# A change to a kernel

A Trainium2 kernel in Tile for eight cores. Each change is traced through the code before it is run; then its result is given, and at the end why.

## The inputs

From the reference program:

~~~python
kernel_name = 'mk_xattn_seq_d1_seqx_r2_fa052a'
~~~

The reference program's inputs, by name, type and shape, before any split over the cores:

~~~text
x: bfloat16 [16, 512, 640]
ctx_2048: bfloat16 [16, 512, 1024]
L0_xattn_to_q_w: bfloat16 [640, 640]
L0_xattn_to_k_w: bfloat16 [1024, 640]
L0_xattn_to_v_w: bfloat16 [1024, 640]
L0_xattn_to_k_object_w: bfloat16 [1024, 640]
L0_xattn_to_v_object_w: bfloat16 [1024, 640]
L0_xattn_to_k_others_w: bfloat16 [1024, 640]
L0_xattn_to_v_others_w: bfloat16 [1024, 640]
L0_xattn_to_k_ip_w: bfloat16 [1024, 640]
L0_xattn_to_v_ip_w: bfloat16 [1024, 640]
L0_xattn_to_out_w: bfloat16 [640, 640]
L0_xattn_to_out_b: bfloat16 [640]
~~~

## The kernel

This version passes the check below.

~~~python
from contextlib import ExitStack
import concourse.bass as bass
from concourse import mybir
from concourse.libnrt import (
    PhysicalAddress,
    get_dma_mask_from_physical,
    logical_to_physical_core_id,
)
from concourse.masks import make_identity
BF = mybir.dt.bfloat16
F32 = mybir.dt.float32
AF = mybir.ActivationFunctionType
ALU = mybir.AluOpType
AX = mybir.AxisListType
PFX = "L0_xattn_to_"
SCALE = 32.0 ** -0.5
GROUPS = [list(range(8))]
SEGS = [("txt", 0, 77), ("obj", 77, 81), ("oth", 81, 85), ("ip", 85, 512)]
WK = {"txt": PFX + "k_w", "obj": PFX + "k_object_w", "oth": PFX + "k_others_w", "ip": PFX + "k_ip_w"}
WV = {"txt": PFX + "v_w", "obj": PFX + "v_object_w", "oth": PFX + "v_others_w", "ip": PFX + "v_ip_w"}
def input_shard_spec():
    allc = ("core_a", "core_b", "hbm")
    return {"x": (allc, None, None), "ctx_2048": (allc, None, None)}
def send_to_rank0(tc, cc, sem, gather, src, slot_of, store, own=lambda: None):
    for arm in tc.SwitchCoreId([mybir.EngineType.Pool, mybir.EngineType.SP], n=256):
        rank = arm.logical % 8
        first = arm.logical - rank
        node = arm.node_id_4
        me = int(arm) % 128
        zero = logical_to_physical_core_id(first, node, trn_type="TRN2")
        if rank == 0:
            own()
            total = 0
            for r in range(1, 8):
                ps = logical_to_physical_core_id(first + r, node, trn_type="TRN2")
                total += bin(get_dma_mask_from_physical(ps, zero)).count("1")
            cc.wait_inc(sem, total, acquire=[gather])
            store()
        else:
            pa = PhysicalAddress.from_phys(zero, node_id=node)
            cc.remote_dma(
                slot_of(rank), src, remote_sem=sem, pid=pa.pnc, routing_id=pa.rid,
                dma_engine_mask=get_dma_mask_from_physical(me, zero),
            )
def plain_attention(tc, ins, emit_out):
    nc = tc.nc
    x, ctx = ins["x"], ins["ctx_2048"]
    with ExitStack() as st:
        cst = st.enter_context(tc.tile_pool(name="pl_c", bufs=1))
        wp = st.enter_context(tc.tile_pool(name="pl_w", bufs=2))
        io = st.enter_context(tc.tile_pool(name="pl_io", bufs=1))
        wk = st.enter_context(tc.tile_pool(name="pl_t", bufs=2))
        ps = st.enter_context(tc.tile_pool(name="pl_ps", bufs=2, space=bass.MemoryType.PSUM))
        ident = cst.tile([128, 128], BF, name="pl_ident")
        make_identity(nc, ident[:])
        wq = cst.tile([128, 5, 640], BF, name="pl_wq")
        nc.sync.dma_start(out=wq[:], in_=ins[PFX + "q_w"].rearrange("(k p) n -> p k n", p=128))
        wo = cst.tile([128, 5, 640], BF, name="pl_wo")
        nc.sync.dma_start(out=wo[:], in_=ins[PFX + "out_w"].rearrange("(k p) n -> p k n", p=128))
        bias = cst.tile([128, 640], BF, name="pl_bias")
        nc.sync.dma_start(out=bias[:], in_=ins[PFX + "out_b"][:].unsqueeze(0).to_broadcast([128, 640]))
        for b in range(2):
            xs = io.tile([128, 4, 640], BF, name="pl_xs")
            nc.sync.dma_start(out=xs[:], in_=x[b].rearrange("(t p) c -> p t c", p=128))
            cs = io.tile([128, 4, 1024], BF, name="pl_cs")
            nc.sync.dma_start(out=cs[:], in_=ctx[b].rearrange("(t p) c -> p t c", p=128))
            xT = io.tile([128, 5, 512], BF, name="pl_xT")
            cT = io.tile([128, 8, 512], BF, name="pl_cT")
            for dst, srct, n in ((xT, xs, 5), (cT, cs, 8)):
                for k in range(n):
                    for t in range(4):
                        pt = ps.tile([128, 128], BF, name="pl_tp")
                        nc.tensor.transpose(pt[:], srct[:, t, k * 128:(k + 1) * 128], ident[:])
                        nc.vector.tensor_copy(dst[:, k, t * 128:(t + 1) * 128], pt[:])
            QT = io.tile([128, 5, 512], BF, name="pl_QT")
            KT = io.tile([128, 5, 512], BF, name="pl_KT")
            for c in range(5):
                pq = ps.tile([128, 512], F32, name="pl_mm")
                for k in range(5):
                    nc.tensor.matmul(pq[:], wq[:, k, c * 128:(c + 1) * 128], xT[:, k, :], start=(k == 0), stop=(k == 4))
                nc.scalar.copy(QT[:, c, :], pq[:])
            V = io.tile([128, 4, 640], BF, name="pl_V")
            cTm = io.tile([128, 8, 4, 128], BF, name="pl_cTm")
            nc.vector.memset(cTm[:], 0.0)
            for si, (s, lo, hi) in enumerate(SEGS):
                h1 = min(hi, 128)
                nc.vector.tensor_copy(cTm[:, :, si, lo:h1], cT[:, :, lo:h1])
            for s, lo, hi in SEGS:
                w = wp.tile([128, 8, 640], BF, name="pl_wkv")
                nc.sync.dma_start(out=w[:], in_=ins[WK[s]].rearrange("(k p) n -> p k n", p=128))
                for c in range(5):
                    pk = ps.tile([128, 512], F32, name="pl_mm")
                    for k in range(8):
                        nc.tensor.matmul(pk[:, lo:hi], w[:, k, c * 128:(c + 1) * 128], cT[:, k, lo:hi], start=(k == 0), stop=(k == 7))
                    nc.scalar.copy(KT[:, c, lo:hi], pk[:, lo:hi])
            vacc = io.tile([128, 640], F32, name="pl_vacc")
            for si, (s, lo, hi) in enumerate(SEGS):
                w = wp.tile([128, 8, 640], BF, name="pl_wkv")
                nc.sync.dma_start(out=w[:], in_=ins[WV[s]].rearrange("(k p) n -> p k n", p=128))
                for t in range(4 if s == "ip" else 1):
                    for h0 in (0, 320):
                        pv = ps.tile([128, 512], F32, name="pl_mm")
                        for k in range(8):
                            lhs = cTm[:, k, si, :] if t == 0 else cT[:, k, t * 128:(t + 1) * 128]
                            nc.tensor.matmul(pv[:, :320], lhs, w[:, k, h0:h0 + 320], start=(k == 0), stop=(k == 7))
                        if t > 0:
                            nc.vector.tensor_copy(V[:, t, h0:h0 + 320], pv[:, :320])
                        elif si == 0:
                            nc.vector.tensor_copy(vacc[:, h0:h0 + 320], pv[:, :320])
                        elif si < 3:
                            nc.vector.tensor_tensor(vacc[:, h0:h0 + 320], pv[:, :320], vacc[:, h0:h0 + 320], ALU.add)
                        else:
                            nc.vector.tensor_tensor(V[:, 0, h0:h0 + 320], pv[:, :320], vacc[:, h0:h0 + 320], ALU.add)
            for qt in range(4):
                attn = wk.tile([128, 640], BF, name="pl_attn")
                for h in range(20):
                    g, r0 = h // 4, 32 * (h % 4)
                    s_ps = ps.tile([128, 512], F32, name="pl_mm")
                    nc.tensor.matmul(s_ps[:], QT[r0:r0 + 32, g, qt * 128:(qt + 1) * 128], KT[r0:r0 + 32, g, :], start=True, stop=True)
                    m = wk.tile([128, 4], F32, name="pl_m")
                    for si, (s, lo, hi) in enumerate(SEGS):
                        nc.vector.tensor_reduce(m[:, si:si + 1], s_ps[:, lo:hi], AX.X, ALU.max)
                    nm = wk.tile([128, 4], F32, name="pl_nm")
                    nc.vector.tensor_scalar(nm[:], m[:], -SCALE, None, ALU.mult)
                    l = wk.tile([128, 4], F32, name="pl_l")
                    p = wk.tile([128, 512], BF, name="pl_p")
                    for si, (s, lo, hi) in enumerate(SEGS):
                        nc.scalar.activation(p[:, lo:hi], s_ps[:, lo:hi], AF.Exp, bias=nm[:, si:si + 1], scale=SCALE, accum_out=l[:, si:si + 1])
                    rl = wk.tile([128, 4], F32, name="pl_rl")
                    nc.vector.reciprocal(rl[:], l[:])
                    pn = wk.tile([128, 512], BF, name="pl_pn")
                    for si, (s, lo, hi) in enumerate(SEGS):
                        nc.vector.tensor_scalar(pn[:, lo:hi], p[:, lo:hi], rl[:, si:si + 1], None, ALU.mult)
                    pt = ps.tile([128, 4, 128], BF, name="pl_tp")
                    for t in range(4):
                        nc.tensor.transpose(pt[:, t, :], pn[:, t * 128:(t + 1) * 128], ident[:])
                    pT = wk.tile([128, 4, 128], BF, name="pl_pT")
                    nc.vector.tensor_copy(pT[:], pt[:])
                    po = ps.tile([128, 32], F32, name="pl_po")
                    for t in range(4):
                        nc.tensor.matmul(po[:], pT[:, t, :], V[:, t, h * 32:(h + 1) * 32], start=(t == 0), stop=(t == 3))
                    nc.scalar.copy(attn[:, h * 32:(h + 1) * 32], po[:])
                pa = ps.tile([128, 5, 128], BF, name="pl_tp")
                for k in range(5):
                    nc.tensor.transpose(pa[:, k, :], attn[:, k * 128:(k + 1) * 128], ident[:])
                aT = wk.tile([128, 5, 128], BF, name="pl_aT")
                nc.vector.tensor_copy(aT[:], pa[:])
                ob = wk.tile([128, 640], BF, name="pl_ob", bufs=3)
                xb = wk.tile([128, 640], F32, name="pl_xb")
                nc.vector.tensor_tensor(xb[:], xs[:, qt, :], bias[:], ALU.add)
                for h0 in (0, 320):
                    pj = ps.tile([128, 512], F32, name="pl_mm")
                    for k in range(5):
                        nc.tensor.matmul(pj[:, :320], aT[:, k, :], wo[:, k, h0:h0 + 320], start=(k == 0), stop=(k == 4))
                    nc.vector.tensor_tensor(ob[:, h0:h0 + 320], pj[:, :320], xb[:, h0:h0 + 320], ALU.add)
                emit_out(b, qt, ob)
Q_W, OUT_W, OUT_B = PFX + "q_w", PFX + "out_w", PFX + "out_b"
LEAD = 3.0
BIAS = 2.0
KSEG = ["txt", "obj", "oth"]
def fast_attention(tc, ins, emit_out):
    nc = tc.nc
    x, ctx = ins["x"], ins["ctx_2048"]
    st = ExitStack()
    cst = st.enter_context(tc.tile_pool(name="c", bufs=1))
    big = st.enter_context(tc.tile_pool(name="big", bufs=6))
    r_p = st.enter_context(tc.tile_pool(name="r", bufs=79))
    t_p = st.enter_context(tc.tile_pool(name="t", bufs=3))
    o_p = st.enter_context(tc.tile_pool(name="o", bufs=2))
    s_ps = st.enter_context(tc.tile_pool(name="sps", bufs=5, space=bass.MemoryType.PSUM))
    m_ps = st.enter_context(tc.tile_pool(name="mps", bufs=3, space=bass.MemoryType.PSUM))
    def row():
        return r_p.tile([128, 512], BF, name="R")
    def big_tile(shape=(128, 8, 640)):
        return big.tile(list(shape), BF, name="big")
    rl_all = cst.tile([128, 8, 20, 4], F32, name="rl_all")
    xn = [cst.tile([128, 4, 640], BF, name=f"xn{b}") for b in range(2)]
    wq = cst.tile([128, 5, 640], BF, name="wq")
    bias = cst.tile([128, 640], BF, name="bias")
    def load_x(eng, b):
        for h in range(2):
            eng.dma_start(out=xn[b][:, 2 * h:2 * h + 2], in_=x[b, 256 * h:256 * h + 256].rearrange("(t p) c -> p t c", p=128))
    def load_ctx(eng, dst, b):
        v = ctx[b].rearrange("(qb qi) (cb r) -> cb qi qb r", qi=32, cb=4)
        for cb in range(4):
            eng.dma_start(out=dst[32 * cb:32 * cb + 32], in_=v[cb])
    def load_w(eng, name):
        w = big_tile()
        v = ins[name].rearrange("(cb t ci) n -> cb ci t n", cb=4, t=8)
        for cb in range(4):
            eng.dma_start(out=w[32 * cb:32 * cb + 32], in_=v[cb])
        return w
    load_x(nc.sync, 0)
    nc.sync.dma_start(out=wq[:], in_=ins[Q_W].rearrange("(t p) n -> p t n", p=128))
    cs = [big_tile((128, 16, 256)), None]
    load_ctx(nc.sync, cs[0], 0)
    wkip = load_w(nc.sync, WK["ip"])
    wvip = load_w(nc.sync, WV["ip"])
    cs[1] = big_tile((128, 16, 256))
    load_ctx(nc.sync, cs[1], 1)
    wk = {s: load_w(nc.sync, WK[s]) for s in KSEG}
    wv = {s: load_w(nc.sync, WV[s]) for s in KSEG}
    load_x(nc.sync, 1)
    wo = big_tile((128, 5, 640))
    nc.sync.dma_start(out=wo[:], in_=ins[OUT_W].rearrange("(t p) n -> p t n", p=128))
    nc.sync.dma_start(out=bias[:], in_=ins[OUT_B][:].unsqueeze(0).to_broadcast([128, 640]))
    ident = cst.tile([128, 128], BF, name="ident")
    make_identity(nc, ident[:])
    rem = cst.tile([128, 8, 86], BF, name="rem")
    txt = cst.tile([128, 8, 154], BF, name="txt")
    sml = cst.tile([128, 8, 96], BF, name="sml")
    oo = cst.tile([128, 8, 16], BF, name="oo")
    vip = [cst.tile([128, 3, 20, 33], BF, name=f"vip{b}") for b in range(2)]
    vmix = [cst.tile([128, 4, 20, 33], BF, name=f"vmix{b}") for b in range(2)]
    srem = cst.tile([128, 20, 33], BF, name="srem")
    stxt = cst.tile([128, 20, 33], BF, name="stxt")
    ssml = cst.tile([128, 20, 33], BF, name="ssml")
    nc.gpsimd.memset(sml[:], 0.0)
    for v in vmix:
        nc.gpsimd.memset(v[:], 0.0)
    for v in vip:
        nc.gpsimd.memset(v[:, :, :, 32:33], 1.0)
    for v in (srem, stxt, ssml):
        nc.gpsimd.memset(v[:, :, 32:33], 1.0)
    cT = [[], []]
    def ctx_transpose(b):
        for t in range(8):
            c = row()
            nc.vector.transpose(c[:].rearrange("p (a c) -> p a c", c=32), cs[b][:, :, t * 32:(t + 1) * 32])
            cT[b].append(c)
            nc.gpsimd.tensor_copy(txt[:, t, b * 77:(b + 1) * 77], c[:, 0:77])
            nc.gpsimd.tensor_copy(oo[:, t, :].rearrange("p (s b n) -> p s b n", s=2, b=2)[:, :, b, :], c[:, 77:85].rearrange("p (s n) -> p s n", s=2))
            nc.gpsimd.tensor_copy(rem[:, t, b * 43:(b + 1) * 43], c[:, 469:512])
        if b == 1:
            nc.gpsimd.tensor_copy(sml[:, :, 0:26], txt[:, :, 128:154])
            nc.gpsimd.tensor_copy(sml[:, :, 32:40], oo[:, :, 0:8])
            nc.gpsimd.tensor_copy(sml[:, :, 64:72], oo[:, :, 8:16])
    xT, QT, KT = {}, {}, {}
    def evac(eng, out, in_):
        (eng.copy if eng is nc.scalar else eng.tensor_copy)(out, in_)
    def x_transpose(b, k, eng):
        ps = m_ps.tile([128, 512], BF, name="mm")
        for t in range(4):
            nc.tensor.transpose(ps[:, t * 128:(t + 1) * 128], xn[b][:, t, k * 128:(k + 1) * 128], ident[:])
        xT[b, k] = row()
        evac(eng, xT[b, k][:], ps[:])
    def q_proj(b, ct, eng):
        ps = m_ps.tile([128, 512], F32, name="mm")
        for k in range(5):
            nc.tensor.matmul(ps[:], wq[:, k, ct * 128:(ct + 1) * 128], xT[b, k][:], start=(k == 0), stop=(k == 4))
        QT[b, ct] = row()
        evac(eng, QT[b, ct][:], ps[:])
    def k_tile(b, ct):
        if (b, ct) not in KT:
            KT[b, ct] = row()
        return KT[b, ct]
    def k_ip(b, ct, eng):
        ps = m_ps.tile([128, 512], F32, name="mm")
        for k in range(8):
            nc.tensor.matmul(ps[:, :427], wkip[:, k, ct * 128:(ct + 1) * 128], cT[b][k][:, 85:512], start=(k == 0), stop=(k == 7))
        evac(eng, k_tile(b, ct)[:, :427], ps[:, :427])
    koo = cst.tile([128, 2, 5, 2, 4], BF, name="koo")
    def k_txt(ct):
        ps = m_ps.tile([128, 512], F32, name="mm")
        v = ps[:, :154].rearrange("p (b n) -> p b n", b=2)
        for k in range(8):
            nc.tensor.matmul(ps[:, :154], wk["txt"][:, k, ct * 128:(ct + 1) * 128], txt[:, k, :], start=(k == 0), stop=(k == 7))
        for b in range(2):
            nc.vector.tensor_copy(k_tile(b, ct)[:, 427:504], v[:, b, :])
    def k_oo(si):
        s = KSEG[1 + si]
        ps = m_ps.tile([128, 512], F32, name="mm")
        for ct in range(5):
            for k in range(8):
                nc.tensor.matmul(ps[:, ct * 8:ct * 8 + 8], wk[s][:, k, ct * 128:(ct + 1) * 128], oo[:, k, si * 8:si * 8 + 8], start=(k == 0), stop=(k == 7))
        nc.vector.tensor_copy(koo[:, si].rearrange("p c b n -> p (c b n)"), ps[:, :40])
        if si == 1:
            for b in range(2):
                for ct in range(5):
                    nc.gpsimd.tensor_copy(k_tile(b, ct)[:, 504:512].rearrange("p (s n) -> p s n", s=2), koo[:, :, ct, b, :])
    def v_block(lhs, w, m, dst, h0):
        ps = m_ps.tile([128, 512], F32, name="mm")
        for k in range(8):
            nc.tensor.matmul(ps[:m, :320], lhs(k), w[:, k, h0:h0 + 320], start=(k == 0), stop=(k == 7))
        nc.vector.tensor_copy(dst[:m, h0 // 32:h0 // 32 + 10, 0:32], ps[:m, :320].rearrange("p (h d) -> p h d", d=32))
    def v_small(h0):
        ps = m_ps.tile([128, 512], F32, name="mm")
        for k in range(8):
            for j, s in enumerate(KSEG):
                nc.tensor.matmul(ps[32 * j:32 * j + 32, :320], sml[:, k, 32 * j:32 * j + 32], wv[s][:, k, h0:h0 + 320], start=(k == 0), stop=(k == 7), tile_position=(0, 32 * j))
        nc.vector.tensor_copy(ssml[:96, h0 // 32:h0 // 32 + 10, 0:32], ps[:96, :320].rearrange("p (h d) -> p h d", d=32))
    def v_moves():
        for b in range(2):
            nc.sync.dma_start(out=vmix[b][0:43, 0], in_=srem[b * 43:(b + 1) * 43])
        nc.sync.dma_start(out=vmix[0][43:120, 1], in_=stxt[0:77])
        nc.sync.dma_start(out=vmix[1][43:94, 1], in_=stxt[77:128])
        nc.sync.dma_start(out=vmix[1][94:120, 1], in_=ssml[0:26])
        for b in range(2):
            nc.sync.dma_start(out=vmix[b][120:124, 2], in_=ssml[32 + 4 * b:36 + 4 * b])
            nc.sync.dma_start(out=vmix[b][124:128, 3], in_=ssml[64 + 4 * b:68 + 4 * b])
    P = {}
    def burst(b, qq, g, pair, block=None):
        nk, nq = (2, 256) if b == 0 else (4, 128)
        tiles = [s_ps.tile([128, 512], F32, name="s") for _ in range(4)]
        for i in range(nk):
            kt = nk * pair + i
            for j in range(4):
                r = slice(32 * j, 32 * j + 32)
                nc.tensor.matmul(tiles[j][:, i * nq:(i + 1) * nq], KT[b, g][r, kt * 128:(kt + 1) * 128], QT[b, g][r, qq * nq:(qq + 1) * nq], start=True, stop=True)
        for j in range(4):
            p = row()[:] if block is None else block[0][:, block[1] + j, :]
            nc.scalar.activation(p, tiles[j][:], AF.Exp, scale=SCALE)
            P[b, qq, g, pair, j] = p
    def p_slice(b, g, qt, kt, j):
        if b == 0:
            a = (kt % 2) * 256 + (qt % 2) * 128
            return P[0, qt // 2, g, kt // 2, j][:, a:a + 128]
        return P[1, qt, g, 0, j][:, kt * 128:kt * 128 + 128]
    attn = {}
    def pv_unit(b, g, qt, u, t):
        n = b * 4 + qt
        ps = m_ps.tile([128, 512], F32, name="mm")
        o = ps[:, :264].rearrange("p (h s d) -> p h s d", h=2, s=4)
        for i in range(2):
            j = 2 * u + i
            h = 4 * g + j
            nc.tensor.matmul(o[:, i], p_slice(b, g, qt, 3, j), vmix[b][:, :, h, :], start=True, stop=False)
            for kt in range(3):
                nc.tensor.matmul(o[:, i, 0, :], p_slice(b, g, qt, kt, j), vip[b][:, kt, h, :], start=False, stop=(kt == 2))
        rl = rl_all[:, n, 4 * g + 2 * u:4 * g + 2 * u + 2, :]
        nc.vector.reciprocal(rl, o[:, :, :, 32])
        nc.vector.tensor_tensor(t[:, 2 * u:2 * u + 2], o[:, :, :, 0:32], rl.unsqueeze(3).to_broadcast([128, 2, 4, 32]), ALU.mult)
    aT, xb = {}, {}
    def out_t(b, qt, ks, eng):
        pt = m_ps.tile([128, 5, 128], BF, name="mm")
        if (b, qt) not in aT:
            aT[b, qt] = o_p.tile([128, 5, 128], BF, name="aT")
            xb[b, qt] = o_p.tile([128, 640], F32, name="xb")
            nc.gpsimd.tensor_tensor(xb[b, qt][:], xn[b][:, qt, :], bias[:], ALU.add)
        for i, k in enumerate(ks):
            nc.tensor.transpose(pt[:, i, :], attn[b, qt][:, k * 128:(k + 1) * 128], ident[:])
        evac(eng, aT[b, qt][:, ks[0]:ks[-1] + 1, :], pt[:, :len(ks), :])
    ob, ops = {}, {}
    def out_m(b, qt, ks, pool=None):
        for h0 in (0, 320):
            if ks[0] == 0:
                ops[b, qt, h0] = (pool or m_ps).tile([128, 512], F32, name="s" if pool else "mm")
            ps = ops[b, qt, h0]
            for k in ks:
                nc.tensor.matmul(ps[:, :320], aT[b, qt][:, k, :], wo[:, k, h0:h0 + 320], start=(k == 0), stop=(k == 4))
            if ks[-1] == 4:
                if h0 == 0:
                    ob[b, qt] = o_p.tile([128, 640], BF, name="ob", bufs=3)
                nc.vector.tensor_tensor(ob[b, qt][:, h0:h0 + 320], ps[:, :320], xb[b, qt][:, h0:h0 + 320], ALU.add)
    A0 = [(0, 0, g, 0) for g in range(5)]
    A1 = [(0, 1, g, 0) for g in range(5)]
    later = [(0, qh, g, 1) for qh in range(2) for g in range(5)]
    later += [(1, qt, g, 0) for qt in range(4) for g in range(5)]
    def vb(b, t, h0):
        v_block(lambda k: cT[b][k][:, 85 + t * 128:213 + t * 128], wvip, 128, vip[b][:, t], h0)
    halves = (0, 320)
    with tc.manual_schedule(engines={mybir.EngineType.PE, mybir.EngineType.DVE, mybir.EngineType.Pool}):
        ctx_transpose(0)
        for k in range(5):
            x_transpose(0, k, nc.scalar)
        for ct in range(5):
            q_proj(0, ct, nc.scalar)
        for ct in range(5):
            k_ip(0, ct, nc.scalar if ct == 0 else nc.vector)
            if ct > 0:
                burst(*A0[ct - 1])
        ctx_transpose(1)
        vl = [(0, t, h0) for t in range(3) for h0 in halves]
        vb(*vl[0])
        burst(*A0[4])
        for i in range(5):
            vb(*vl[i + 1])
            burst(*A1[i])
        for ct in range(5):
            k_txt(ct)
        for ct in range(2):
            k_ip(1, ct, nc.vector)
        k_oo(0)
        for ct in range(2, 4):
            k_ip(1, ct, nc.vector)
        k_oo(1)
        k_ip(1, 4, nc.vector)
        burst(*later[0])
        for h0 in halves:
            v_block(lambda k: rem[:, k, :], wvip, 86, srem, h0)
        burst(*later[1])
        for h0 in halves:
            v_block(lambda k: txt[:, k, 0:128], wv["txt"], 128, stxt, h0)
        burst(*later[2])
        for h0 in halves:
            v_small(h0)
        v_moves()
        burst(*later[3])
        vb(1, 0, 0)
        later = later[4:]
        v1 = [(t, h0) for t in range(3) for h0 in halves][1:]
        ready = {}
        clk = {"PE": 0.0, "ACT": 0.0, "DVE": 0.0, "Pool": 0.0}
        banks = [0.0] * 3
        sbanks = [0.0] * 5
        live = 15 + 8 + 56
        work = []
        class Task:
            def __init__(self, key, pe, deps, evac, fn, *a, eng="DVE", rows=0, due=99, bank=True, pool=0.0, pre=0.0):
                self.key, self.pe, self.deps, self.evac, self.fn, self.a = key, pe, deps, evac, fn, a
                self.eng, self.rows, self.due, self.bank, self.pool, self.pre = eng, rows, due, bank, pool, pre
            def start(self):
                t = clk["PE"]
                for d in self.deps:
                    if d not in ready:
                        return None
                    t = max(t, ready[d])
                if self.bank:
                    t = max(t, min(banks))
                return t
            def run(self):
                t = self.start()
                adds = None
                if self.pool:
                    d = max(clk["DVE"], t + self.pe + 0.2) + self.evac
                    adds = nc.vector if max(clk["Pool"], d) + 1.05 > d + 0.35 + BIAS else nc.gpsimd
                self.fn(*self.a, *([adds] if self.pool else []))
                clk["PE"] = t + self.pe
                end = clk["PE"] + 0.2
                if self.pre:
                    clk["Pool"] = max(clk["Pool"], t) + self.pre
                if self.evac:
                    clk[self.eng] = max(clk[self.eng], end) + self.evac
                    end = clk[self.eng] + 0.08
                if self.bank:
                    banks.remove(min(banks))
                    banks.append(end)
                if self.pool and adds is nc.vector:
                    clk["DVE"] += 0.35
                    end = clk["DVE"] + 0.1
                elif self.pool:
                    clk["Pool"] = max(clk["Pool"], end) + self.pool
                    end = clk["Pool"] + 0.1
                ready[self.key] = end
        first = {(1, g): later.index((1, 0, g, 0)) for g in range(5)}
        def proj(i):
            if i < 5:
                t, h0 = v1[i]
                return Task(("v1", i), 1.32, [], .42, vb, 1, t, h0, rows=-8 if i == 4 else 0)
            if i < 10:
                k = i - 5
                return Task(("xT", k), .3, [], .5, x_transpose, 1, k, nc.scalar, eng="ACT", rows=1, due=first[1, 0] - 3)
            ct = i - 10
            return Task(("Q", ct), 1.33, [("xT", k) for k in range(5)], .5, q_proj, 1, ct, nc.vector, rows=-4 if ct == 4 else 1, due=first[1, ct] - 2)
        tt = {}
        def pv_a(b, g, qt):
            if (b, qt) not in attn:
                attn[b, qt] = o_p.tile([128, 640], BF, name="attn", bufs=4)
            tt[b, g, qt] = t_p.tile([128, 4, 4, 32], BF, name="t")
            pv_unit(b, g, qt, 0, tt[b, g, qt])
        def pv_b(b, g, qt, eng):
            t = tt[b, g, qt]
            pv_unit(b, g, qt, 1, t)
            t2 = t_p.tile([128, 4, 2, 32], BF, name="t2")
            eng.tensor_tensor(t2[:], t[:, :, 0:2, :], t[:, :, 2:4, :], ALU.add)
            eng.tensor_tensor(attn[b, qt][:, g * 128:(g + 1) * 128].rearrange("p (h d) -> p h d", d=32), t2[:, :, 0, :], t2[:, :, 1, :], ALU.add)
        npj = 0
        order = [(0, g, 2 * qh + i) for qh in range(2) for g in range(5) for i in range(2)]
        order += [(1, g, qt) for qt in range(4) for g in range(5)]
        for b, g, qt in order:
            end = (b, g, qt) == (1, 4, 3)
            p_dep = [("P", b, qt // 2 if b == 0 else qt, g)] + [("v1", i) for i in range(5 * b)]
            if end:
                work.append(Task(("T", b, qt, 0), .25, [("attn", b, qt, gg) for gg in range(4)], .45, out_t, b, qt, range(4), nc.scalar, eng="ACT", pre=1.35))
                work.append(Task(("M", b, qt, 0), 1.3, [("T", b, qt, 0)], 0, out_m, b, qt, range(4), s_ps, bank=False))
            work.append(Task(("pva", b, g, qt), .29, p_dep, .54, pv_a, b, g, qt))
            work.append(Task(("attn", b, qt, g), .29, p_dep + [("pva", b, g, qt)], .54, pv_b, b, g, qt, pool=1.05))
            if npj < 15:
                work.append(proj(npj))
                npj += 1
            if end:
                work.append(Task(("T", b, qt), .1, [("attn", b, qt, g)], .2, out_t, b, qt, [4], nc.vector))
                work.append(Task(("M", b, qt), .35, [("T", b, qt), ("M", b, qt, 0)], .8, out_m, b, qt, [4], s_ps, bank=False))
            elif g == 4:
                work.append(Task(("T", b, qt), .35, [("attn", b, qt, gg) for gg in range(5)], .58, out_t, b, qt, range(5), nc.scalar, eng="ACT", pre=1.35))
                work.append(Task(("M", b, qt), 1.65, [("T", b, qt)], .8, out_m, b, qt, range(5)))
        for g in range(4):
            ready["P", 0, 0, g] = 0.0
        total, done = sum(w.pe for w in work) - 5, 0.0
        n = 0
        sends = []
        blocks = []
        where = {}
        n_blocks = 3
        def release(w):
            nonlocal live
            nonlocal pvs
            if w.key[0] != "attn":
                return
            pvs += 1
            _, b, qt, g = w.key
            keys = [(1, qt, g, 0)] if b == 1 else [(0, qt // 2, g, p) for p in range(2)]
            for k in keys:
                pv_left[k] = pv_left.get(k, 1 if b == 1 else 2) - 1
                if pv_left[k] == 0:
                    if where.get(k) is None:
                        live -= 4
                    else:
                        where[k][2] -= 1
                        if where[k][1:] == [2, 0]:
                            blocks.remove(where[k])
        pv_left = {}
        pvs = 0
        def room():
            if live + 4 <= 79:
                return True
            return len(blocks) < n_blocks or any(x[1] < 2 for x in blocks)
        def place(k):
            nonlocal live
            if live + 4 <= 79:
                live += 4
                return None
            x = next((x for x in blocks if x[1] < 2), None)
            if x is None:
                x = [big_tile((128, 10, 512)), 0, 0]
                blocks.append(x)
            x[1] += 1
            x[2] += 1
            where[k] = x
            return (x[0], 4 * (x[1] - 1))
        def run_task(w):
            nonlocal live, done
            work.remove(w)
            w.run()
            live += w.rows
            done += w.pe
            release(w)
            if w.key[0] == "M" and len(w.key) == 3:
                sends.append((ready[w.key], w.key[1], w.key[2]))
        while work or n < len(later):
            while sends and sends[0][0] <= max(clk["PE"], clk["Pool"]) + 0.2:
                _, b, qt = sends.pop(0)
                emit_out(b, qt, ob[b, qt])
                clk["Pool"] += 0.3
            while True:
                due = next((w for w in work if w.due <= n), None) if n < len(later) else None
                if due is None:
                    break
                run_task(due)
            t = clk["PE"]
            best, when = None, 1e9
            if n < len(later) and room() and n <= LEAD + len(later) * pvs / 40:
                best, when = "burst", max(t, sorted(sbanks)[3], ready.get(("Q", later[n][2]), 0) if later[n][0] else 0)
                if when <= t + 0.15:
                    when = -1
            if when > 0:
                for w in work[:20]:
                    s = w.start()
                    if s is not None and s < when - 0.1:
                        best, when = w, s
                        if s <= t + 0.05:
                            break
            if best == "burst":
                b, qq, g, pair = later[n]
                burst(*later[n], place(later[n]))
                t = max(t, when) + 0.6
                clk["PE"] = t
                sb = sorted(sbanks)
                for i in range(4):
                    clk["ACT"] = max(clk["ACT"], t + 0.1) + 0.48
                    sb[i] = clk["ACT"] + 0.1
                sbanks = sb
                live -= 2 * ((b == 0 and qq == 1 and pair == 1) or (b == 1 and qq == 3))
                if pair == 1 or b == 1:
                    ready["P", b, qq, g] = clk["ACT"] + 0.15
                n += 1
            else:
                assert best is not None
                run_task(best)
        for _, b, qt in sends:
            emit_out(b, qt, ob[b, qt])
    return rl_all, st
def kernel(tc, ins, outs):
    nc = tc.nc
    out = outs[0].rearrange("b s c -> (b s) c")
    gather = nc.dram_tensor("gather", [8, 8, 128, 640], BF)
    with tc.collective(replica_groups=GROUPS, shared_outs=[gather[:]], sems=8) as cc:
        cc.wait_entry_barrier(synchronizes=[gather[:]])
        def emit_out(b, qt, ob):
            n = b * 4 + qt
            def store():
                nc.sync.dma_start(out=out.rearrange("(r n p) c -> r n p c", r=8, n=8)[1:8, n], in_=gather[1:8, n])
            send_to_rank0(tc, cc, cc.sems[n], gather[:, n], ob[:], lambda r: gather[r, n], store,
                          lambda: nc.sync.dma_start(out=out[n * 128:(n + 1) * 128, :], in_=ob[:]))
        rl_all, st = fast_attention(tc, ins, emit_out)
        st.close()
~~~

## The check

Each version is built for the chip and then run in the instruction-level simulator with its race detector on. The run must end, and the outputs must be finite and agree with the reference within bounds. A version can fail by a data race, a semaphore race, a deadlock, NaN or inf, wrong values, a read of memory that it has not written, or a refusal by the build. The simulator fills memory that was never written with NaN and refuses most reads of bytes that still belong to an earlier tile. Tile gives a tile its slot at its first write; tiles of one tag take their slots in the order in which the code first writes them, while other ready work may be reordered; a deadlock over slots is found when the kernel is built.

## Change 1, to the kernel above

~~~diff
--- before.py
+++ after.py
@@ -317,19 +317,29 @@
             return P[0, qt // 2, g, kt // 2, j][:, a:a + 128]
         return P[1, qt, g, 0, j][:, kt * 128:kt * 128 + 128]
     attn = {}
-    def pv_unit(b, g, qt, u, t):
+    def pv(b, g, qt, eng):
+        if (b, qt) not in attn:
+            attn[b, qt] = o_p.tile([128, 640], BF, name="attn", bufs=4)
+        t = t_p.tile([128, 4, 4, 32], BF, name="t")
         n = b * 4 + qt
-        ps = m_ps.tile([128, 512], F32, name="mm")
-        o = ps[:, :264].rearrange("p (h s d) -> p h s d", h=2, s=4)
-        for i in range(2):
-            j = 2 * u + i
-            h = 4 * g + j
-            nc.tensor.matmul(o[:, i], p_slice(b, g, qt, 3, j), vmix[b][:, :, h, :], start=True, stop=False)
-            for kt in range(3):
-                nc.tensor.matmul(o[:, i, 0, :], p_slice(b, g, qt, kt, j), vip[b][:, kt, h, :], start=False, stop=(kt == 2))
-        rl = rl_all[:, n, 4 * g + 2 * u:4 * g + 2 * u + 2, :]
-        nc.vector.reciprocal(rl, o[:, :, :, 32])
-        nc.vector.tensor_tensor(t[:, 2 * u:2 * u + 2], o[:, :, :, 0:32], rl.unsqueeze(3).to_broadcast([128, 2, 4, 32]), ALU.mult)
+        parts = []
+        for u in range(2):
+            ps = m_ps.tile([128, 512], F32, name="mm")
+            o = ps[:, :264].rearrange("p (h s d) -> p h s d", h=2, s=4)
+            for i in range(2):
+                j = 2 * u + i
+                h = 4 * g + j
+                nc.tensor.matmul(o[:, i], p_slice(b, g, qt, 3, j), vmix[b][:, :, h, :], start=True, stop=False)
+                for kt in range(3):
+                    nc.tensor.matmul(o[:, i, 0, :], p_slice(b, g, qt, kt, j), vip[b][:, kt, h, :], start=False, stop=(kt == 2))
+            rl = rl_all[:, n, 4 * g + 2 * u:4 * g + 2 * u + 2, :]
+            nc.vector.reciprocal(rl, o[:, :, :, 32])
+            parts.append((o, rl))
+        for u, (o, rl) in enumerate(parts):
+            nc.vector.tensor_tensor(t[:, 2 * u:2 * u + 2], o[:, :, :, 0:32], rl.unsqueeze(3).to_broadcast([128, 2, 4, 32]), ALU.mult)
+        t2 = t_p.tile([128, 4, 2, 32], BF, name="t2")
+        eng.tensor_tensor(t2[:], t[:, :, 0:2, :], t[:, :, 2:4, :], ALU.add)
+        eng.tensor_tensor(attn[b, qt][:, g * 128:(g + 1) * 128].rearrange("p (h d) -> p h d", d=32), t2[:, :, 0, :], t2[:, :, 1, :], ALU.add)
     aT, xb = {}, {}
     def out_t(b, qt, ks, eng):
         pt = m_ps.tile([128, 5, 128], BF, name="mm")
@@ -406,7 +416,7 @@
         live = 15 + 8 + 56
         work = []
         class Task:
-            def __init__(self, key, pe, deps, evac, fn, *a, eng="DVE", rows=0, due=99, bank=True, pool=0.0, pre=0.0):
+            def __init__(self, key, pe, deps, evac, fn, *a, eng="DVE", rows=0, due=99, bank=1, pool=0.0, pre=0.0):
                 self.key, self.pe, self.deps, self.evac, self.fn, self.a = key, pe, deps, evac, fn, a
                 self.eng, self.rows, self.due, self.bank, self.pool, self.pre = eng, rows, due, bank, pool, pre
             def start(self):
@@ -416,7 +426,7 @@
                         return None
                     t = max(t, ready[d])
                 if self.bank:
-                    t = max(t, min(banks))
+                    t = max(t, sorted(banks)[self.bank - 1])
                 return t
             def run(self):
                 t = self.start()
@@ -432,9 +442,9 @@
                 if self.evac:
                     clk[self.eng] = max(clk[self.eng], end) + self.evac
                     end = clk[self.eng] + 0.08
-                if self.bank:
+                for _ in range(self.bank):
                     banks.remove(min(banks))
-                    banks.append(end)
+                banks.extend([end - 0.35 * (self.bank - 1), end][2 - self.bank:])
                 if self.pool and adds is nc.vector:
                     clk["DVE"] += 0.35
                     end = clk["DVE"] + 0.1
@@ -444,26 +454,15 @@
                 ready[self.key] = end
         first = {(1, g): later.index((1, 0, g, 0)) for g in range(5)}
         def proj(i):
-            if i < 5:
+            if i >= 10:
+                i -= 10
                 t, h0 = v1[i]
                 return Task(("v1", i), 1.32, [], .42, vb, 1, t, h0, rows=-8 if i == 4 else 0)
-            if i < 10:
-                k = i - 5
-                return Task(("xT", k), .3, [], .5, x_transpose, 1, k, nc.scalar, eng="ACT", rows=1, due=first[1, 0] - 3)
-            ct = i - 10
+            if i < 5:
+                k = i
+                return Task(("xT", k), .3, [], .6, x_transpose, 1, k, nc.vector, rows=1, due=first[1, 0] - 3)
+            ct = i - 5
             return Task(("Q", ct), 1.33, [("xT", k) for k in range(5)], .5, q_proj, 1, ct, nc.vector, rows=-4 if ct == 4 else 1, due=first[1, ct] - 2)
-        tt = {}
-        def pv_a(b, g, qt):
-            if (b, qt) not in attn:
-                attn[b, qt] = o_p.tile([128, 640], BF, name="attn", bufs=4)
-            tt[b, g, qt] = t_p.tile([128, 4, 4, 32], BF, name="t")
-            pv_unit(b, g, qt, 0, tt[b, g, qt])
-        def pv_b(b, g, qt, eng):
-            t = tt[b, g, qt]
-            pv_unit(b, g, qt, 1, t)
-            t2 = t_p.tile([128, 4, 2, 32], BF, name="t2")
-            eng.tensor_tensor(t2[:], t[:, :, 0:2, :], t[:, :, 2:4, :], ALU.add)
-            eng.tensor_tensor(attn[b, qt][:, g * 128:(g + 1) * 128].rearrange("p (h d) -> p h d", d=32), t2[:, :, 0, :], t2[:, :, 1, :], ALU.add)
         npj = 0
         order = [(0, g, 2 * qh + i) for qh in range(2) for g in range(5) for i in range(2)]
         order += [(1, g, qt) for qt in range(4) for g in range(5)]
@@ -472,20 +471,19 @@
             p_dep = [("P", b, qt // 2 if b == 0 else qt, g)] + [("v1", i) for i in range(5 * b)]
             if end:
                 work.append(Task(("T", b, qt, 0), .25, [("attn", b, qt, gg) for gg in range(4)], .45, out_t, b, qt, range(4), nc.scalar, eng="ACT", pre=1.35))
-                work.append(Task(("M", b, qt, 0), 1.3, [("T", b, qt, 0)], 0, out_m, b, qt, range(4), s_ps, bank=False))
-            work.append(Task(("pva", b, g, qt), .29, p_dep, .54, pv_a, b, g, qt))
-            work.append(Task(("attn", b, qt, g), .29, p_dep + [("pva", b, g, qt)], .54, pv_b, b, g, qt, pool=1.05))
+                work.append(Task(("M", b, qt, 0), 1.3, [("T", b, qt, 0)], 0, out_m, b, qt, range(4), s_ps, bank=0))
+            work.append(Task(("attn", b, qt, g), .58, p_dep, .93, pv, b, g, qt, pool=1.05, bank=2))
             if npj < 15:
                 work.append(proj(npj))
                 npj += 1
             if end:
                 work.append(Task(("T", b, qt), .1, [("attn", b, qt, g)], .2, out_t, b, qt, [4], nc.vector))
-                work.append(Task(("M", b, qt), .35, [("T", b, qt), ("M", b, qt, 0)], .8, out_m, b, qt, [4], s_ps, bank=False))
+                work.append(Task(("M", b, qt), .35, [("T", b, qt), ("M", b, qt, 0)], .8, out_m, b, qt, [4], s_ps, bank=0))
             elif g == 4:
                 work.append(Task(("T", b, qt), .35, [("attn", b, qt, gg) for gg in range(5)], .58, out_t, b, qt, range(5), nc.scalar, eng="ACT", pre=1.35))
                 work.append(Task(("M", b, qt), 1.65, [("T", b, qt)], .8, out_m, b, qt, range(5)))
         for g in range(4):
-            ready["P", 0, 0, g] = 0.0
+            ready["P", 0, 0, g] = 1.8
         total, done = sum(w.pe for w in work) - 5, 0.0
         n = 0
         sends = []
@@ -543,20 +541,20 @@
                 emit_out(b, qt, ob[b, qt])
                 clk["Pool"] += 0.3
             while True:
-                due = next((w for w in work if w.due <= n), None) if n < len(later) else None
+                due = next((w for w in work if w.due <= n and live + w.rows <= 79), None) if n < len(later) else None
                 if due is None:
                     break
                 run_task(due)
             t = clk["PE"]
             best, when = None, 1e9
-            if n < len(later) and room() and n <= LEAD + len(later) * pvs / 40:
+            if n < len(later) and room() and (later[n][0] == 0 or ("Q", later[n][2]) in ready) and n <= LEAD + len(later) * pvs / 40:
                 best, when = "burst", max(t, sorted(sbanks)[3], ready.get(("Q", later[n][2]), 0) if later[n][0] else 0)
                 if when <= t + 0.15:
                     when = -1
             if when > 0:
                 for w in work[:20]:
                     s = w.start()
-                    if s is not None and s < when - 0.1:
+                    if s is not None and s < when - 0.1 and live + w.rows <= 79:
                         best, when = w, s
                         if s <= t + 0.05:
                             break
~~~

### Trace

1. Hunks in order.
 - `pv_unit` becomes `pv`: both halves u=0,1 in one call, two "mm" PSUM tiles, `rl_all` slices, tags t, t2 and attn.
 - `Task.bank` becomes a count, and `start` takes `sorted(banks)[self.bank - 1]`.
 - `run` removes `bank` entries and extends by as many.
 - `proj` order becomes xT, Q, v1, and x_transpose for b=1 evacuates on nc.vector. `pv_a`/`pv_b` go.
 - One "attn" task replaces pva+attn, and `bank=0` replaces False.
 - `ready["P",0,0,g]` is 1.8.
 - Due tasks and chosen tasks are gated by `live + w.rows <= 79`, and a b=1 burst by `("Q", g) in ready`.

2. Operands of `pv`. `o` is [128,2,4,33] in one bank: 264 fp32 = 1056 B. Each half uses its own tile. Reciprocal reads PSUM and writes fp32 SBUF. The multiply has one PSUM and one SBUF input and writes bf16 `t` in SBUF. The adds are SBUF only, so Pool is legal. `t` is filled 0:2 and 2:4 before `t2` reads it, and `rl` is written before the multiply that reads it. In a bank, the i=1 `start=True` matmul clears bits only after the i=0 group is complete, and the clear leaves data in place (the Trainium skill, PSUM). Nothing is read unwritten.

3. Can two "mm" tiles per call jam the three-slot tag? PE writes u0 then u1, and DVE does recip0, recip1, mul0, mul1. Both tiles are released after the multiplies, with no third tile needed meanwhile. The next call needs two slots; if it follows directly, its second waits at most for a DVE multiply earlier in program order. `out_m` closes each m_ps tile before taking the next, and the split form uses s_ps. Every wait points backward, and `mps` 3 plus `sps` 5 stays at 8 banks.

4. The `run` list code. bank=2: `[..][0:]` adds two. bank=1: `[end, end][1:]` adds one. bank=0: `[2:]` adds none, and `if self.bank` skips the index -1. The banks list keeps three entries. `self.fn(*self.a, adds)` matches `pv(b, g, qt, eng)`.

5. x_transpose on vector: `evac` calls `tensor_copy` from a bf16 PSUM tile to a bf16 SBUF row. VectorE may read PSUM in any dtype at element alignment (the Trainium skill, PSUM). The operand is legal.

6. The row pool is the sharp question: `live` begins at 15+8+56 = 79 of 79, and v1,4, which frees eight cT rows, now comes last. With `rows=-4`, could Q4 pass the gate while Q0..Q3 (rows=1) are refused? That would book five xT rows as free while later matmuls still read them. Could a due Q also run before its xT, where `start()` gives None? The loop needs running. `first[1,g]` is 6+g, so xT is due at n=3 and Q ct at n=4+ct; the burst bound is n <= 3+0.65·pvs.

7. First trips. n=0: burst (0,0,4,1), no row room, block 1; PE 0.6. The next burst would start at 2.24; attn0 starts at 1.8 and xT0 is refused at 80; attn0 runs, PE 2.38. Burst (0,1,0,1) goes to block 1, and QT[0,0] and KT[0,0] end: live 77, n=2. xT0 and xT1 run: live 79. xT2 is refused; attn1 runs at 4.19, completing g0, so eight rows go: live 71. Burst (0,1,1,1): 75, then 73, n=3.

8. Middle trips. At n=3 xT2, xT3, xT4 are due and fit: live 76, all five before any Q is due, so `start()` is never None. Burst (0,1,2,1) goes to block 2: live 74, n=4. Q0 runs due: 75. Burst (0,1,3,1): 79, then 77, n=5. Q1 runs due: 78. The bound 4.3 stops bursts; attn2 runs; Q2 starts at 11.82, before attn3 at 12.48: live 79. Only Q3 would be refused here, and Q4 admitted, if a Q were chosen now. At PE 13.15 attn3 starts at once and stands first in the list, so the scan breaks on it. It frees eight: 71.

9. Then burst (0,1,4,1): 75, 73, n=6. Q3 starts at 14.33 against attn4 at 14.59 and runs: 74. attn4 runs, pvs=5, bound 6.25; burst (1,0,0,0) has Q0 ready: live 78, n=7. At 16.84 Q4 starts before attn5 (17.10) and runs after Q0..Q3: live 74. So Q4 is truly the last xT reader, and its evacuation writes QT[1,4] only after its matmuls have read xT, so no extra row is needed. These are numbers of the Python model, fixed at build, so the order is certain.

10. v1 later: tasks 0..3 have rows 0 and task 4 has -8. All have no deps and equal starts, and the strict `<` keeps list order, so v1,4 is last reader of cT[1]. `p_dep` makes b=1 attn follow all five, so `vip[1]` is written before it is read. The b=1 bursts take QT only through the new `in ready` test.

11. Can the loop reach `assert best is not None`? live never exceeds 79, so rows-0 tasks always pass. For attn number 20+i the burst needed is n=7+i, and the bound allows 16+0.65i, reaching 28 at the end against 26. v1 stands before attn15 in the list, inside the window of 20 when needed. It closes.

12. Tag "big": wvip lives longer, until v1,4. Live at once: wvip, wo and at most `n_blocks = 3`, which is 5 of 6 slots. A block is [10,512] bf16 = 10240 B, equal to [8,640]. The earlier weights are read out by v_small before any block is written. No jam.

13. Tags attn (4), t (3), aT/xb (2): T(b,qt) stands directly after the g=4 attn and is taken as soon as Pool's modelled add ends; a fifth attn tile is needed only ten or more tasks after the pair two before it. `t` now lives within one call, shorter than under pva/attn. M follows its T in the list. emit_out and its semaphores are untouched, and `sends` still fire on M keys of length 3.

14. Weighing: the riskiest new access is QT[1,4]'s row write under the full R pool. It is closed by the run of step 8 and 9, where attn3 frees eight rows before Q3 and Q4 are picked. The other suspicions close in code. Forecast: passes, with a small remaining risk in late trips not run number by number, where a slot cycle would appear at build.

Verdict before the run: it passes the check (chance of passing: 84 in 100).

### Result

The version passed the check.

## Why change 1 passed

A near version deadlocked:

~~~text
concourse.bass_interp.DeadlockException: Deadlock detected!
Tile R_1099 (needed by I-1100, InstTensorCopy from kernel.py::240) is waiting for a slot of tag 'R' (without tag= or offset=, a tile's tag is its name) of pool 'r' (bufs=79); all of that tag's slots are held by R_1059, R_1061, R_1063, R_1065, R_290, R_298, R_306, R_314, R_322, R_333, R_344, R_358, R_360, R_362, R_364, R_375, R_389, R_391, R_393, R_395, R_406, R_420, R_422, R_424, R_426, R_437, R_451, R_453, R_455, R_457, R_459, R_464, R_469, R_474, R_479, R_484, R_489, R_494, R_524, R_526, R_528, R_530, R_554, R_556, R_558, R_560, R_584, R_586, R_588, R_590, R_614, R_616, R_618, R_620, R_644,  [cut]
[cut]
~~~

From that version to this one:

~~~diff
--- before.py
+++ after.py
@@ -542,5 +542,5 @@
                 clk["Pool"] += 0.3
             while True:
-                due = next((w for w in work if w.due <= n), None) if n < len(later) else None
+                due = next((w for w in work if w.due <= n and live + w.rows <= 79), None) if n < len(later) else None
                 if due is None:
                     break
@@ -548,5 +548,5 @@
             t = clk["PE"]
             best, when = None, 1e9
-            if n < len(later) and room() and n <= LEAD + len(later) * pvs / 40:
+            if n < len(later) and room() and (later[n][0] == 0 or ("Q", later[n][2]) in ready) and n <= LEAD + len(later) * pvs / 40:
                 best, when = "burst", max(t, sorted(sbanks)[3], ready.get(("Q", later[n][2]), 0) if later[n][0] else 0)
                 if when <= t + 0.15:
@@ -555,5 +555,5 @@
                 for w in work[:20]:
                     s = w.start()
-                    if s is not None and s < when - 0.1:
+                    if s is not None and s < when - 0.1 and live + w.rows <= 79:
                         best, when = w, s
                         if s <= t + 0.05:
~~~

The change was most exposed at the row pool. `live = 15 + 8 + 56` already equals the 79 buffers of pool "r", and `proj` now puts `x_transpose`, which takes a row, before the v1 tasks whose last one frees eight.

The deciding line is `if s is not None and s < when - 0.1 and live + w.rows <= 79:`. After the first burst, which goes to a "big" block, the model stands at PE 0.6. xT0 could start then, ahead of attn0 at 1.8, but 79 + 1 = 80 refuses it. xT0 and xT1 enter only after burst (0,1,0,1) has lowered `live` to 77.

The near version lacks that test, so recounting it picks xT0 at 0.6 with all 79 rows held. Its message fits: tile R_1099, wanted by an InstTensorCopy, waits for tag 'R' with bufs=79 all held. That the tile is xT0's row is likely; the message does not name it. By the same recount xT1, xT2 and xT3 are picked next. The stuck vector copy keeps xT0 to xT2 from freeing the three "mm" tiles, so PE stops at xT3, before the `pv` matmuls and the burst that would release rows. The 79 slots come from the code and the message; that the first write takes one comes from the description of the check. The build found the cycle, so no program existed.

On a chip. No chip run of this version is shown, and a pass in the simulator leaves that open.

The trace in hindsight. The forecast was right, and steps 6 and 7 reached the deciding gate; step 7 recounts exactly.

Step 8 is false in its order: "Burst (0,1,2,1) goes to block 2" does not come next. The window `work[:20]` already holds the first v1 task, which starts at 6.58 before the burst's 7.01. Then attn2 runs at 9.83, before burst (0,1,3,1), not after Q1. "Q2 starts at 11.82 ... live 79" is wrong: Q2 runs due at 13.52, after attn3, giving 73. "The bound 4.3" is 4.95 when bursts stop at n=5. attn3 starts at 12.34, not at "PE 13.15", with `live` at 78, so Q3 would not be refused there; it leaves 70, not 71.

Step 9 is false: "Q3 starts at 14.33" should be 16.03, due at n=7; "live 78" after burst (1,0,0,0) is 77; Q4 "At 16.84" is 18.14. Burst (0,1,4,1) gives 74 and then 72, not "75, 73". attn4 runs at 14.85, before Q3, which leaves 78, not 74. attn5 runs at 17.36, before Q4, which leaves 66, not 74. Q4 still follows Q0 to Q3.

Step 13's "directly after the g=4 attn" is inexact: Q3 and Q4 stand between that attn task and its T for the first two query tiles. The pass settles the late trips of steps 11 and 13.

To carry over. When a change reorders tasks that a build-time Python scheduler places, recount the pool's live tiles at each pick, and check that every path that picks a row-taking task tests the pool's size. When running such a scheduler by hand, scan its whole candidate window.
